# A change to a kernel

A Trainium2 kernel in raw Bass. Each change is traced through the code before it is run; then its result is given, and at the end why.

## The inputs

From the reference program:

~~~python
kernel_name = 'mk_flamingo_gated_d4_seqx_r8_903d22'
~~~

The reference program's inputs, by name, type and shape:

~~~text
x: float32 [32, 128, 128]
itok_S_0_31: int32 [128]
ctx_1024: float32 [32, 128, 128]
mask_1x1xSxS2_ik0: int32 [1, 1, 128, 128]
g_xattn: float32 [4]
g_ffn: float32 [4]
L0_ffn_phi_w: float32 [2048, 128]
L0_ffn_phi_b: float32 [2048]
L0_ffn_expert_w: float32 [64, 128, 128]
L0_ffn_expert_b: float32 [64, 128]
L1_xattn_Wq: float32 [128, 128]
L1_xattn_bq: float32 [128]
L1_xattn_Wk: float32 [128, 128]
L1_xattn_bk: float32 [128]
L1_xattn_Wv: float32 [128, 128]
L1_xattn_bv: float32 [128]
L1_xattn_Wo: float32 [128, 128]
L1_xattn_bo: float32 [128]
L1_ffn_centroids: float32 [16, 128]
L1_ffn_expert_biases: float32 [16]
L1_ffn_Wr: float32 [16, 128, 128]
L1_ffn_br: float32 [16, 128]
L1_ffn_Ws: float32 [2, 128, 128]
L1_ffn_bs: float32 [2, 128]
L2_ffn_gate_w: float32 [128, 8]
L2_ffn_w1: float32 [8, 128, 512]
L2_ffn_w2: float32 [8, 512, 128]
L3_xattn_Wq: float32 [128, 128]
L3_xattn_bq: float32 [128]
L3_xattn_Wk: float32 [128, 128]
L3_xattn_bk: float32 [128]
L3_xattn_Wv: float32 [128, 128]
L3_xattn_bv: float32 [128]
L3_xattn_Wo: float32 [128, 128]
L3_xattn_bo: float32 [128]
L3_ffn_gate_w: float32 [128, 8]
L3_ffn_gate_b: float32 [8]
L3_ffn_w1: float32 [8, 128, 512]
L3_ffn_b1: float32 [8, 512]
L3_ffn_w2: float32 [8, 512, 128]
L3_ffn_b2: float32 [8, 128]
~~~

## The kernel

This version passes the check below. Parts that the changes do not touch are left out, as marked.

~~~python
import numpy as np
from contextlib import ExitStack
import concourse.bass as bass
from concourse import mybir
F32 = mybir.dt.float32
F32R = mybir.dt.float32r
BF16 = mybir.dt.bfloat16
I32 = mybir.dt.int32
U32 = mybir.dt.uint32
ALU = mybir.AluOpType
ACT = mybir.ActivationFunctionType
AX = mybir.AxisListType
B, S, D = 32, 128, 128
GB = 4
# ... lines 15 to 21 left out
NX, FF = 8, 512
FC = FF // 128
CAP = 32
TOPK = 2
# ... lines 26 to 29 left out
    def link(self, ins):
        ins.then_inc(self.sem, 1)
        self.k += 1
        self.eng.wait_ge(self.sem, self.base + self.k)
# ... lines 34 to 41 left out
        self.per, self.n = per, n
# ... lines 43 to 56 left out
    def sb(self, name, shape, dt=F32):
        return self.ctx.enter_context(self.nc.sbuf_tensor(f"{self.name}_{name}", shape, dt))
# ... lines 59 to 65 left out
class Front:
    def __init__(self, st, p):
        self.st, self.p = st, p
# ... lines 69 to 93 left out
    def scalar(self, eng, n, u, counted=True):
# ... lines 95 to 98 left out
        nc.scalar.activation(self.xnT[u][:], self.ps[:], ACT.Copy).then_inc(self.xnT_ready, 1)
# ... lines 100 to 107 left out
        self.st, self.p = st, p
# ... lines 109 to 112 left out
        self.waited = st.sem("tail_waited")
# ... lines 114 to 142 left out
def over_groups(eng, body, steps=None, per=0):
# ... lines 144 to 152 left out
def over_groups_skewed(eng, body, steps=None, per=0):
# ... lines 154 to 167 left out
    for rows in (96, 64, 32):
# ... lines 169 to 171 left out
def stage_a(nc, p, d):
    PB = 16
    with Stage(nc, "A") as st:
# ... lines 175 to 196 left out
        def pick(eng, i, u, engine, copy):
# ... lines 198 to 200 left out
            for q, tok in enumerate(toks):
                eng.wait_ge(w_used, s0 + q + 1)
                stand(eng, w_waited[u])
                copy(wring[u][:, q, :], ctxT[:, bass.ds(tok, 1), :].rearrange("p a o -> p (a o)")).then_inc(w_ready[u], 1)
        @block.sync
        def _(sp):
# ... lines 207 to 212 left out
            for i, name in enumerate(("phi_b", "phi_b_slots")):
                for row in range(3):
                    sp.dma_start(raw[i][32 * row:32 * row + 1, :], d[name]).then_inc(raw_in[i], 16)
# ... lines 216 to 220 left out
        def _(g):
            for dst, src in ((graw[:, 0:4], d["g_xattn"]), (graw[:, 4:8], d["g_ffn"])):
                g.dma_start(dst, src.rearrange("(a n) -> a n", a=1).to_broadcast([128, 4])).then_inc(g_in, 16)
# ... lines 224 to 286 left out
        def _(a):
            a.wait_ge(g_in, 32)
            nc.scalar.activation(p.gate[:], graw[:], ACT.Tanh).then_inc(gate_ready, 1)
            for g in range(NG):
                a.wait_ge(xT_ps, g + 1)
                nc.scalar.activation(xnT[:, g * GB:(g + 1) * GB, :],
                                     front[g % 2][:].rearrange("p (a d) -> p a d", a=GB), ACT.Copy).then_inc(xT_ready, 1)
            a.wait_ge(tok_in, 16)
            a.wait_ge(ctx_in, 16)
            with a.Fori(0, S // PB // 2) as i:
                pick(a, i, 1, mybir.EngineType.Activation,
                     lambda dst, x: nc.scalar.activation(dst, x, ACT.Copy))
                for u in range(2):
                    k = i * 2 + u
                    a.wait_ge(y_ps, k + 1)
                    nc.scalar.activation(yT[:, :, bass.ds(k * PB, PB)],
                                         pos[u][:].rearrange("p (s b) -> p b s", s=PB), ACT.Copy).then_inc(y_out, 1)
        @block.tensor
        def _(t):
# ... lines 306 to 327 left out
            t.wait_ge(y_out, S // PB + 2)
# ... lines 329 to 334 left out
class SoftUnit:
    RING = 4
    def __init__(self, st, size, probs_used, phiT, bias3):
        self.st, self.size, self.ng = st, size, 512 // size
# ... lines 339 to 361 left out
    def vector(self, eng, k, w, prev):
# ... lines 363 to 370 left out
        nc.vector.tensor_tensor(self.grouped(w), lg, self.m[:, w % 2, :].unsqueeze(2)
                                .to_broadcast([128, self.ng, self.size]), ALU.subtract).then_inc(self.diff_done, 1)
# ... lines 373 to 386 left out
    def gpsimd(self, eng, k, w):
        e = self.grouped(w)
        eng.wait_ge(self.inverse_done, k + 1)
        self.st.nc.gpsimd.tensor_tensor(e, e, self.r[:, w % 2, :].unsqueeze(2)
                                        .to_broadcast([128, self.ng, self.size]), ALU.mult).then_inc(self.probs_ready, 1)
NQ = NE_L0 // 512
UG = GB * NQ
def stage_b1(nc, p, d, XtT):
    LAG = 3
    with Stage(nc, "B1") as st:
# ... lines 397 to 401 left out
        consts, acc_done = st.sem("consts"), st.sem("acc_done")
        block = st.block()
        @block.gpsimd
        def _(g):
            nc.gpsimd.memset(zero[:], 0.0).then_inc(consts, 1)
# ... lines 407 to 437 left out
        def _(t):
            credit(t, (probs_used, soft.RING))
            front.tensor(t, 0, 0)
            t.wait_ge(consts, 1)
# ... lines 442 to 464 left out
def stage_mid(nc, p, d, XtT, yn):
    NC = NE_L0 // 128
    with Stage(nc, "M") as st:
# ... lines 468 to 482 left out
        def _(g):
            g.wait_ge(var_ready, 1)
            nc.gpsimd.tensor_tensor(rs[:], mv[:, :, 1], p.mhalf[:, 0:NC], ALU.pow).then_inc(rs_ready, 1)
# ... lines 486 to 517 left out
        def _(t):
# ... lines 519 to 529 left out
            for q in range(4):
                t.wait_ge(back, q + 1)
                for c in range(4 * q, 4 * q + 4):
                    cols = slice((c % 4) * 128, (c % 4 + 1) * 128)
# ... lines 534 to 540 left out
def stage_b2(nc, p, d, yn, Yt):
    LAG = 3
    with Stage(nc, "B2") as st:
# ... lines 544 to 552 left out
        put, Yt_in = st.sem("put"), st.sem("Yt_in")
        block = st.block()
        @block.sync
        def _(sp):
            for a4 in range(4):
                sp.dma_start(scratch.rearrange("s (c a) h -> a s c h", a=4)[a4], yn[32 * a4:32 * a4 + 32, :, :])\
                    .then_inc(put, 16)
            sp.wait_ge(put, 64)
# ... lines 561 to 595 left out
        def _(a):
            credit(a, (front.xnT_ready, 1), (ct_moved, 2))
            front.scalar(a, 0, 0, False)
            def move(k, w):
                a.wait_ge(ct_ready, k + 1 + soft.RING)
                a.wait_ge(ct_used, k + 1)
                nc.scalar.activation(CT[w % 2][:], ct_ps[w % 2][:], ACT.Copy).then_inc(ct_moved, 1)
# ... lines 603 to 656 left out
def stage_attn(nc, p, d, name, gate, rope, first):
# ... lines 658 to 675 left out
    with Stage(nc, name) as st:
# ... lines 677 to 714 left out
        split_d = {k: [nc.dram_tensor(f"{name}_{k}split{u}", (2, 128, GD), F32, kind="Internal").ap() for u in range(2)]
                   for k in "qk"}
# ... lines 717 to 719 left out
        def free(a):
# ... lines 721 to 725 left out
        def _(sp):
            def load_ctx(n):
                sp.dma_start(cT[n % 2][:].rearrange("p (a d) -> p a d", a=GB), d["ctxT"][:, n * GB:(n + 1) * GB, :])\
                    .then_inc(s[f"c_in{n % 2}"], 16)
            load_ctx(0)
            sp.dma_start(W_all[:], d[f"{name}_W"]).then_inc(s["w_in"], 16)
            sp.dma_start(bias_all[:], d[f"{name}_b"]).then_inc(s["w_in"], 16)
            if rope:
                sp.dma_start(tab_all[:], d["rope"]).then_inc(s["w_in"], 16)
            sp.dma_start(bo[:], d[f"{name}_bo"].to_broadcast([128, 128])).then_inc(s["w_in"], 16)
            sp.dma_start(mi[:], d[f"{name}_mask"]).then_inc(s["w_in"], 16)
            load_ctx(1)
            def spread(n):
# ... lines 739 to 743 left out
                def put(k):
# ... lines 745 to 759 left out
            for n in range(NG):
                if n < 2:
                    sp.wait_ge(s["zeroed"], n + 1)
# ... lines 763 to 767 left out
        def _(g):
            def zero(u):
                if first:
                    nc.gpsimd.memset(p.KS[u][:].bitcast(F32), 0.0).then_inc(s["zeroed"], 1)
                else:
                    g.sem_inc(s["zeroed"], 1)
# ... lines 774 to 794 left out
        def _(v):
# ... lines 796 to 809 left out
            v.wait_ge(s["w_in"], 16 * NW)
# ... lines 811 to 813 left out
            def take(use, n):
# ... lines 815 to 817 left out
                if use == "x":
                    nc.vector.tensor_copy(xnT[:], bank[:]).then_inc(free(a), 1)
                elif use == "v":
# ... lines 821 to 830 left out
                    v.sem_inc(free(a), 1)
                else:
# ... lines 833 to 844 left out
                    ins.then_inc(free(a), 1)
                    if use[1:] or not rope:
                        v.wait_ge(free(a), a // 2 + 1)
# ... lines 848 to 855 left out
            def divide(b):
                n, cols = b // GB, slice((b % GB) * 128, (b % GB + 1) * 128)
# ... lines 858 to 862 left out
            def add_output(n):
# ... lines 864 to 866 left out
                nc.vector.scalar_tensor_tensor(xg, aux[a % 2][:].rearrange("p (a d) -> p a d", a=GB),
                                               p.gate[:, gate:gate + 1], xg, ALU.mult, ALU.add).then_inc(free(a), 1)
            def add_constant(n):
                a = turn_of["out", n]
                v.wait_ge(free(a), a // 2 + 1)
# ... lines 872 to 875 left out
            v.sem_inc(free(0), 1)
# ... lines 877 to 915 left out
        def _(a):
            def upper(k, n):
# ... lines 918 to 920 left out
                nc.scalar.activation(hi[k][:], t1[k][:], ACT.Copy).then_inc(s[k + "_hi"], 1)
# ... lines 922 to 930 left out
            def move(k):
# ... lines 932 to 934 left out
                nc.scalar.activation(PT[k % 3][:], pt[k % 2][:], ACT.Copy).then_inc(s["pt_moved"], 1)
# ... lines 936 to 949 left out
        def _(t):
            t.wait_ge(s["w_in"], 16 * NW)
            t.wait_ge(s["const_ready"], 1)
            nc.tensor.matmul(aux[0][:, 0:128], bvb[:], W["WoT"][:], start=True, stop=True).then_inc(s["aux_full"], 1)
            def put(use, n):
# ... lines 955 to 966 left out
                else:
                    if use == "q":
                        x = turn_of["x", n]
                        t.wait_ge(free(x), x // 2 + 1)
                    if use == "k":
                        t.wait_ge(s[f"c_in{u}"], 16 * (n // 2 + 1))
# ... lines 973 to 1040 left out
class Router:
    STEPS = 9
    def __init__(self, st, p, name, ne, over_chosen):
        self.st, self.p, self.name, self.ne, self.over_chosen = st, p, name, ne, over_chosen
# ... lines 1045 to 1055 left out
        self.waited, self.turn_waited = s("waited"), s("turn_waited")
        self.G_ready, self.GT_ps, self.GT_ready, self.G_used = s("G_ready"), s("GT_ps"), s("GT_ready"), s("G_used")
    def load(self, eng, d):
        eng.dma_start(self.W[:], d[self.name + "_rW"]).then_inc(self.in_, 16)
        eng.dma_start(self.b[:], d[self.name + "_rb"].to_broadcast([128, self.ne])).then_inc(self.in_, 16)
# ... lines 1061 to 1115 left out
    def scalar_turn(self, eng, n, u):
        eng.wait_ge(self.GT_ps, n + 1)
        k = GB * self.ne
        self.st.nc.scalar.activation(self.GT[u][0:k, :], self.ps[0:k, 128:256], ACT.Copy).then_inc(self.GT_ready, 1)
def stage_l1_ffn(nc, p, d):
    NO = NR // 2
    with Stage(nc, "F1") as st:
# ... lines 1123 to 1133 left out
        s = {k: st.sem(k) for k in ("w_in", "blk_in", "zeroed", "v_step", "ws_ready", "e_ready", "even_used", "odd_used",
# ... lines 1135 to 1137 left out
        def _(sp):
            sp.dma_start(Ws[:], d["L1F_WsT"]).then_inc(s["w_in"], 16)
            sp.dma_start(bs[64:65, :, :], d["L1F_bs"]).then_inc(s["w_in"], 16)
            rt.load(sp, d)
            sp.dma_start(WrT[:], d["L1F_WrT"]).then_inc(s["w_in"], 16)
            sp.wait_ge(s["zeroed"], 1)
            for j in range(GB):
                sp.dma_start(blk[j * NR:(j + 1) * NR, j * D:(j + 1) * D], d["L1F_br"]).then_inc(s["blk_in"], 16)
        @block.gpsimd
        def _(g):
            nc.gpsimd.memset(blk[:], 0.0).then_inc(s["zeroed"], 1)
# ... lines 1149 to 1162 left out
        def _(v):
# ... lines 1164 to 1169 left out
            v.wait_ge(s["w_in"], 48)
            v.wait_ge(s["zeroed"], 1)
# ... lines 1172 to 1231 left out
        def _(t):
            credit(t, (front.xn_used, 2), (front.xnT_used, 2), (s["odd_used"], 2))
            front.tensor(t, 0, 0)
            t.wait_ge(s["w_in"], 48)
            t.wait_ge(s["blk_in"], 64)
# ... lines 1237 to 1270 left out
def stage_l2_attn(nc, p, d):
    SCALE = float(np.sqrt(D // 16))
    with Stage(nc, "A2") as st:
# ... lines 1274 to 1348 left out
        def _(a):
            for t in range(NG + 1):
                if t < NG:
# ... lines 1352 to 1354 left out
                    nc.scalar.activation(xnT[t % 2][:], front[:], ACT.Copy).then_inc(s["xnT_ready"], 1)
                if t >= 1:
# ... lines 1357 to 1360 left out
                    for j in range(GB):
                        nc.scalar.activation(E[n % 2][:, j * 128:(j + 1) * 128], sc[n % 2][:, j * 128:(j + 1) * 128], ACT.Exp,
                                             bias=negm[:, n % 2, j:j + 1], scale=SCALE,
# ... lines 1364 to 1402 left out
def stage_l2_ffn(nc, p, d, gate):
    NP2 = B // 2
    SL = NX * CAP
# ... lines 1406 to 1410 left out
    with Stage(nc, "F2") as st:
# ... lines 1412 to 1415 left out
        w1, w2 = st.sb("w1", [128, NX, FF]), st.sb("w2", [128, NX, FC, 128])
# ... lines 1417 to 1419 left out
        iota, upper = st.sb("iota", [128, 2 * SL]), st.sb("upper", [128, 128])
# ... lines 1421 to 1423 left out
        work = [st.sb(f"work{i}", [128, S]) for i in range(RW)]
        PT = [st.sb(f"PT{i}", [128, S]) for i in range(RW)]
        MT = [st.sb(f"MT{i}", [128, S]) for i in range(RW)]
# ... lines 1427 to 1431 left out
        s = {k: st.sem(k) for k in (
            "w_in", "c_in", "v_step", "xn_ready", "xnT_ps", "xnT_ready", "logits", "diff", "exp", "probs", "probs_T",
            "rows", "mask_T", "chosen_ready", "ranked", "G_ready", "match_ready", "gathered", "xg_ready",
# ... lines 1435 to 1438 left out
        def _(sp):
            for dst, src in ((W[:], d["L2_gate_w"]), (upper[:], d["upper"]), (iota[:], d["iota"].to_broadcast([128, 2 * SL]))):
                sp.dma_start(dst, src).then_inc(s["c_in"], 16)
            sp.dma_start(w1[:], d["F2_w1"]).then_inc(s["w_in"], 16)
            sp.dma_start(w2[:], d["F2_w2"]).then_inc(s["w_in"], 16)
        @block.gpsimd
        def _(g):
            credit(g, (tail.rstd_done, 2))
            g.wait_ge(s["G_ready"], 1)
            for i in range(NP2):
                g.wait_ge(s["match_ready"], NP2 + i + 1)
                mi = match[i % 2][:].rearrange("p (a c) -> p a c", c=CAP)
                nc.gpsimd.tensor_tensor(mi, mi, G[:, i * 2 * NX:(i + 1) * 2 * NX].unsqueeze(2)
                                        .to_broadcast([128, 2 * NX, CAP]), ALU.mult).then_inc(s["weighted"], 1)
# ... lines 1453 to 1456 left out
        def _(v):
# ... lines 1458 to 1467 left out
            nc.vector.tensor_tensor(L[:], lg, m[:].unsqueeze(2).to_broadcast([128, B, NX]), ALU.subtract)\
# ... lines 1469 to 1472 left out
            nc.vector.tensor_tensor(L[:], L[:], m[:].unsqueeze(2).to_broadcast([128, B, NX]), ALU.mult)\
# ... lines 1474 to 1486 left out
            for i in range(RW):
                nc.vector.tensor_scalar(MT[i][:], work[i][:], -1.0, None, ALU.is_equal)
                ins = nc.vector.scalar_tensor_tensor(PT[i][:], work[i][:], -1.0, yb[0][:, i * 128:(i + 1) * 128],
                                                     ALU.is_equal, ALU.mult)
            ins.then_inc(s["rows"], 1)
# ... lines 1492 to 1494 left out
            v.wait_ge(s["ranked"], 1)
            v.wait_ge(s["chosen_ready"], 1)
            steps.link(nc.vector.tensor_tensor(slot[:], ob[1][:, 0:B * NX], chosen[:], ALU.mult))
            v.wait_ge(s["c_in"], 48)
            def find(k):
# ... lines 1500 to 1504 left out
                nc.vector.tensor_tensor(match[k % 2][:].rearrange("p (a c) -> p a c", c=CAP),
                                        iota[:].rearrange("p (a c) -> p a c", c=CAP),
                                        slot[:, i * 2 * NX:(i + 1) * 2 * NX].unsqueeze(2)
                                        .to_broadcast([128, 2 * NX, CAP]), ALU.is_equal).then_inc(s["match_ready"], 1)
# ... lines 1509 to 1535 left out
        def _(a):
            for n in range(NG):
# ... lines 1538 to 1540 left out
                nc.scalar.activation(rot[n % 2][:], hb[n % 2][:], ACT.Copy).then_inc(s["xnT_ready"], 1)
            a.wait_ge(s["diff"], 1)
            nc.scalar.activation(L[:], L[:], ACT.Exp).then_inc(s["exp"], 1)
            def take(i):
                a.wait_ge(s["gathered"], i + 1)
                nc.scalar.activation(xg[:, 2 * i:2 * i + 2, :], gb[i % 2][:].rearrange("p (a c) -> p a c", a=2), ACT.Copy)\
                    .then_inc(s["xg_ready"], 1)
            def take_turned(i):
# ... lines 1549 to 1551 left out
                nc.scalar.activation(WT[i % 2][:], gb[0][:], ACT.Copy).then_inc(s["WT_ready"], 1)
                a.wait_ge(s["y_turned"], i + 1)
                nc.scalar.activation(rot[i % 2][:], gb[1][:], ACT.Copy).then_inc(s["yT_ready"], 1)
# ... lines 1555 to 1568 left out
        def _(t):
            t.wait_ge(s["c_in"], 48)
# ... lines 1571 to 1590 left out
            t.wait_ge(s["rows"], 1)
            for k, rows in enumerate((MT, PT)):
                for i in range(RW):
                    ins = nc.tensor.transpose(yb[1][:, (k * RW + i) * 128:(k * RW + i + 1) * 128], rows[i][:], p.ident[:])
            ins.then_inc(s["mask_T"], 1)
            t.wait_ge(s["chosen_ready"], 1)
            nc.tensor.matmul(ob[1][:, 0:B * NX], upper[:], chosen[:], start=True, stop=True).then_inc(s["ranked"], 1)
# ... lines 1598 to 1639 left out
            def put_back(i):
# ... lines 1641 to 1643 left out
                for j in range(2):
                    for c in range(2):
                        cols = slice((2 * j + c) * 128, (2 * j + c + 1) * 128)
                        ins = nc.tensor.matmul(ob[i % 2][:, j * D:(j + 1) * D], WT[i % 2][:, cols], rot[i % 2][:, cols],
# ... lines 1648 to 1651 left out
            t.wait_ge(s["w_in"], 32)
# ... lines 1653 to 1660 left out
                if 1 <= q - PUT <= NP2:
                    put_back(q - PUT - 1)
                if 0 <= q - PUT < NP2:
                    turn(q - PUT)
def stage_l3_ffn(nc, p, d, name, gate, out):
    NT = B * TOPK * S // 128 + NX - 1
# ... lines 1667 to 1673 stand in the diff
        w1 = st.sb("w1", [128, NX, FF])
# ... lines 1675 to 1683 stand in the diff
        at = [0]
# ... lines 1685 to 1691 stand in the diff
        L, work = st.sb("L", [128, B, NX]), st.sb("work", [128, B, NX])
        mx = st.sb("mx", [128, 3, B])
        oh = st.sb("oh", [128, TOPK, B, NX])
        M16 = st.sb("M16", [128, B, NX], BF16)
        picked = st.sb("picked", [128, TOPK, B, NX])
        gates = st.sb("gates", [128, TOPK, B])
        gsc = st.sb("gsc", [128, TOPK, B])
# ... lines 1699 to 1703 left out
        base = st.sb("base", [128, 2 * NX])
        ecmp, ecnt, etab = st.sb("ecmp", [1, NT, NX - 1]), st.sb("ecnt", [1, NT]), st.sb("etab", [1, NT], I32)
        slot, sloti, parti = st.sb("slot", [128, NC]), st.sb("sloti", [128, NC], I32), st.sb("parti", [128, 2, NC], I32)
        part16 = st.sb("part16", [128, 2, NC], BF16)
        ohr = st.sb("ohr", [128, NC, 128], BF16)
        oht = st.sb("oht", [128, NC, NT], BF16)
# ... lines 1710 to 1716 stand in the diff
        hT = [st.sb(f"hT{u}", [128, FF]) for u in range(2)]
        ys = [st.sb(f"ys{i}", [128, D]) for i in range(RY)]
        yl = [ohr[:].rearrange("p c k -> p (c k)").bitcast(F32).rearrange("p (b d) -> p b d", d=D), xnall[:]]
        xb = st.bank("xT")
        hb = [st.bank(f"h{u}") for u in range(2)]
        tb = [st.bank(f"t{u}") for u in range(2)]
# ... lines 1723 to 1738 stand in the diff
        @block.sync
        def _(sp):
            for dst, src in ((rW[:], d[name + "_rW"]), (rb[:], d[name + "_rb"].to_broadcast([128, NX]))):
                sp.dma_start(dst, src).then_inc(s["r_in"], 16)
# ... lines 1743 to 1749 stand in the diff
            for j in range(GB):
# ... lines 1751 to 1766 stand in the diff
            for n in range(NG):
                sp.wait_ge(s["x_new"], n + 1)
                sp.dma_start(out[:, n * GB:(n + 1) * GB, :], xgroup(p, n)).then_inc(s["stored"], 16)
            sp.wait_ge(s["stored"], 16 * NG)
        @block.gpsimd
# ... lines 1772 to 1777 stand in the diff
            for q in range(NCH):
                cols = slice(q * CH, (q + 1) * CH)
                g.wait_ge(s["oht_ready"], q + 1)
                nc.gpsimd.tensor_tensor(val[:, cols, 1, :], oht[:, cols, :],
                                        place[:, cols].unsqueeze(2).to_broadcast([128, CH, NT]), ALU.mult)\
                    .then_inc(s["val_ready"], 1)
            def fetch(i):
                if i >= RG:
                    g.wait_ge(s["xT_ps"], i - RG + 1)
                g.indirect_dma_start(xg[i % RG][:], None, xn_d, bass.IndirectOffsetOnAxis(gidx[:, i:i + 1], 0))\
# ... lines 1788 to 1795 stand in the diff
                fetch(i)
            for i in range(NT):
                if i + RG < NT:
                    fetch(i + RG)
                if i >= 3:
                    bring(i - 3)
            for i in range(NT - 3, NT):
                bring(i)
            for n in range(NG):
                g.wait_ge(s["part_sum"], n + 1)
                g.wait_ge(s["scaled"], n + 1)
                cols = slice(n * GB, (n + 1) * GB)
                nc.gpsimd.tensor_tensor(xgroup(p, n), yl[0][:, cols, :], yl[1][:, cols, :], ALU.add).then_inc(s["x_new"], 1)
        @block.vector
        def _(v):
# ... lines 1811 to 1816 left out
            for e in range(NX):
                v.wait_ge(s["w1_hi"], e + 1)
                nc.vector.tensor_tensor(w1lo[:, e, :], w1[:, e, :], w1hi[:, e, :].bitcast(F32), ALU.subtract)\
                    .then_inc(s["w1_split"], 1)
            v.wait_ge(s["c_in"], 64)
            nc.vector.tensor_copy(strict16[:], strict[:])
            nc.vector.tensor_copy(iota16[:], iota)
            steps.link(nc.vector.tensor_copy(iotat16[:], iota_t))
            def across(t):
                return t.unsqueeze(2).to_broadcast([128, B, NX])
            v.wait_ge(s["r_in"], 32)
            v.wait_ge(s["logits"], NG)
            steps.link(nc.vector.tensor_tensor(L[:], ib[:, 0:B * NX].rearrange("p (b e) -> p b e", e=NX),
                                               rb[:].unsqueeze(1).to_broadcast([128, B, NX]), ALU.add))
            for c in range(TOPK):
                steps.link(nc.vector.tensor_reduce(mx[:, c, :], L[:], AX.X, ALU.max))
                steps.link(nc.vector.tensor_tensor(work[:], L[:], across(mx[:, c, :]), ALU.is_equal))
                steps.link(nc.vector.tensor_tensor(work[:], work[:], rev.unsqueeze(1).to_broadcast([128, B, NX]), ALU.mult))
                steps.link(nc.vector.tensor_reduce(mx[:, 2, :], work[:], AX.X, ALU.max))
                steps.link(nc.vector.tensor_tensor(oh[:, c, :, :], work[:], across(mx[:, 2, :]), ALU.is_equal))
                if c == 0:
                    steps.link(nc.vector.scalar_tensor_tensor(L[:], oh[:, 0, :, :], LOW, L[:], ALU.mult, ALU.add))
            nc.vector.tensor_tensor(M16[:], oh[:, 0, :, :], oh[:, 1, :, :], ALU.add).then_inc(s["M_ready"], 1)
            nc.vector.tensor_tensor(mx[:, 2, :], mx[:, 1, :], mx[:, 0, :], ALU.subtract).then_inc(s["diff"], 1)
            v.wait_ge(s["ranked"], 1)
            rank = tb[0]
            steps.link(nc.vector.tensor_copy(cnt[:], rank[:, B * NX:(B + 1) * NX]))
            steps.link(nc.vector.tensor_tensor(cmp[:], cnt[:].unsqueeze(2).to_broadcast([128, NX, 32]),
                                               steps128.unsqueeze(1).to_broadcast([128, NX, 32]), ALU.is_gt))
            steps.link(nc.vector.tensor_reduce(cnt[:], cmp[:], AX.X, ALU.add))
            sm = small[:, 0:2 * NX * NX].rearrange("p (a e) -> p a e", e=NX)
            steps.link(nc.vector.tensor_tensor(sm, tri.rearrange("p (a e) -> p a e", e=NX),
                                               cnt[:].unsqueeze(1).to_broadcast([128, 2 * NX, NX]), ALU.mult))
            steps.link(nc.vector.tensor_reduce(base[:], sm, AX.X, ALU.add))
            steps.link(nc.vector.tensor_tensor(work[:], rank[:, 0:B * NX].rearrange("p (b e) -> p b e", e=NX),
                                               base[:, 0:NX].unsqueeze(1).to_broadcast([128, B, NX]), ALU.add))
            steps.link(nc.vector.tensor_tensor(picked[:], oh[:], work[:].unsqueeze(1).to_broadcast([128, TOPK, B, NX]),
                                               ALU.mult))
            steps.link(nc.vector.tensor_reduce(slot[:].rearrange("p (c b) -> p c b", c=TOPK), picked[:], AX.X, ALU.add))
            steps.link(nc.vector.tensor_copy(sloti[:], slot[:]))
            nc.vector.tensor_scalar(parti[:, 0, :], sloti[:], 127, None, ALU.bitwise_and)
            steps.link(nc.vector.tensor_scalar(parti[:, 1, :], sloti[:], 7, None, ALU.arith_shift_right))
            steps.link(nc.vector.tensor_copy(part16[:], parti[:]))
            for q in range(NCH):
                cols = slice(q * CH, (q + 1) * CH)
                nc.vector.tensor_tensor(oht[:, cols, :], iotat16[:].unsqueeze(1).to_broadcast([128, CH, NT]),
# ... lines 1863 to 1871 stand in the diff
            steps.link(nc.vector.tensor_reduce(ecnt[:], ecmp[:], AX.X, ALU.add))
            nc.vector.tensor_copy(etab[:], ecnt[:]).then_inc(s["tab_ready"], 1)
            v.wait_ge(s["exp"], 1)
            steps.link(nc.vector.tensor_scalar(gates[:, 0, :], mx[:, 2, :], 1.0, None, ALU.add))
            steps.link(nc.vector.reciprocal(gates[:, 0, :], gates[:, 0, :]))
            steps.link(nc.vector.tensor_tensor(gates[:, 1, :], mx[:, 2, :], gates[:, 0, :], ALU.mult))
            nc.vector.tensor_scalar(gsc[:], gates[:], p.gate[:, gate:gate + 1], None, ALU.mult)
            steps.link(nc.vector.tensor_tensor(picked[:], oh[:], gates[:].unsqueeze(3).to_broadcast([128, TOPK, B, NX]),
                                               ALU.mult))
# ... lines 1881 to 1891 stand in the diff
                    v.wait_ge(s["h_ps"], i - 1)
                steps.link(nc.vector.tensor_copy(xhi[i % 2][:], xb[:, 0:128]))
                nc.vector.tensor_tensor(xlo[i % 2][:], xb[:, 0:128], xhi[i % 2][:].bitcast(F32), ALU.subtract)\
                    .then_inc(s["xs_ready"], 1)
            def move(i):
                v.wait_ge(s["turned"], i + 1)
# ... lines 1898 to 1907 left out
            for i in range(NT + 1):
                if i + 2 < NT:
# ... lines 1910 to 1923 left out
        def _(a):
            for n in range(NG):
# ... lines 1926 to 1928 left out
                nc.scalar.activation(xnT[n % 2][:], hb[n % 2][:], ACT.Copy).then_inc(s["xnT_ready"], 1)
                if n == 0:
                    a.wait_ge(s["w_in"], 16)
                nc.scalar.activation(w1hi[:, n, :], w1[:, n, :], ACT.Copy).then_inc(s["w1_hi"], 1)
            a.wait_ge(s["diff"], 1)
# ... lines 1934 to 1939 stand in the diff
                                     ACT.Copy).then_inc(s["GT_ready"], 1)
            def gelu(i):
                a.wait_ge(s["h_ps"], i + 1)
                if i >= 2:
                    a.wait_ge(s["turned"], i - 1)
                nc.scalar.activation(hs[i % 2][:], hb[i % 2][:], ACT.Gelu).then_inc(s["h_ready"], 1)
            def leave(i):
                a.wait_ge(s["y_ps"], i + 1)
                if i >= RY:
                    a.wait_ge(put[i % RY], 16 * (i // RY))
                nc.scalar.activation(ys[i % RY][:], yb[i % 2][:, 0:D], ACT.Copy).then_inc(s["y_out"], 1)
            for i in range(NT + 2):
                if i < NT:
# ... lines 1953 to 1955 left out
            for n in range(NG):
                a.wait_ge(yl_in[n], 32)
                for j in range(GB):
                    b = n * GB + j
                    ins = nc.scalar.activation(yl[1][:, b, :], yl[1][:, b, :], ACT.Copy,
                                               scale=gsc[:, 1, b:b + 1])
                ins.then_inc(s["scaled"], 1)
        @block.tensor
        def _(t):
            t.wait_ge(s["r_in"], 32)
# ... lines 1966 to 1980 left out
            t.wait_ge(s["M_ready"], 1)
            t.wait_ge(s["ones_set"], 2)
# ... lines 1983 to 1985 left out
            for b in range(B):
                ins = nc.tensor.matmul(rank[:, (b + 1) * NX:(B + 1) * NX].rearrange("p (b e) -> p b e", e=NX), ones16[:],
                                       M16[:, b:b + 1, :].to_broadcast([128, B - b, NX]), start=False, stop=(b == B - 1),
                                       skip_group_check=True)
            ins.then_inc(s["ranked"], 1)
# ... lines 1991 to 1996 stand in the diff
            ins.then_inc(s["who_ps"], 1)
            t.wait_ge(s["G_ready"], 1)
            for n in range(NG):
                dst = hb[n // GB][0:GB * NX, (n % GB) * 128:(n % GB + 1) * 128]
                ins = nc.tensor.transpose(dst, G[:, n * GB:(n + 1) * GB, :].rearrange("p b e -> p (b e)"), p.ident[:])
            ins.then_inc(s["GT_ps"], 1)
            t.wait_ge(s["GT_ready"], 2)
            t.wait_ge(s["blk_in"], 64)
            t.wait_ge(s["tab_ready"], 1)
            t.wait_ge(s["w2_in"], 16)
            t.wait_ge(s["w1_split"], NX)
            t.wait_ge(s["b1_moved"], 32)
# ... lines 2009 to 2013 left out
            def first(i, e):
# ... lines 2015 to 2018 left out
                hi = w1hi[:, bass.ds(e, 1), :].rearrange("p a f -> p (a f)")
                lo = w1lo[:, bass.ds(e, 1), :].rearrange("p a f -> p (a f)")
# ... lines 2021 to 2023 left out
                nc.tensor.matmul(dst, ones2[:], b1r[:, bass.ds(e, 1), :].rearrange("p a f -> p (a f)"),
# ... lines 2025 to 2033 left out
            def second(i, e):
# ... lines 2035 to 2037 left out
                for c in range(FC):
                    ins = nc.tensor.matmul(yb[i % 2][:, 0:D], hT[i % 2][:, c * 128:(c + 1) * 128],
                                           w2[:, bass.ds(e, 1), c * 128:(c + 1) * 128].rearrange("p a o -> p (a o)"),
# ... lines 2041 to 2050 left out
            for i in range(NT + 2):
                if i < NT and i % PER == 0:
                    k = min(PER, NT - i)
# ... lines 2054 to 2056 left out
                if i < NT:
                    first(i, expert[i])
                if i + 2 < NT:
                    turn_x(i + 2)
                if 1 <= i <= NT:
# ... lines 2062 to 2076 left out
def build(nc, d, out, layers=range(1, 9)):
    ctx = ExitStack()
    with ctx:
        p = P()
        def sb(name, shape, dt=F32, at=ctx):
            return at.enter_context(nc.sbuf_tensor(name, shape, dt))
# ... lines 2083 to 2115 left out
def attn_layouts(name, n, c, w, rope):
    wt = lambda k: n(w[f"{name}_xattn_W{k}"])
    bt = lambda k: n(w[f"{name}_xattn_b{k}"])
    rot = np.arange(D).reshape(H, 2, HD // 2)[:, ::-1].reshape(D)
    across = np.arange(D).reshape(NHG, NHG, HD).transpose(1, 0, 2).reshape(D)
    rows = {"q": across, "k": across, "v": np.arange(D), "o": np.arange(D)}
    return {f"{name}_W": c(np.stack([wt(k)[rows[k]].T for k in "qkvo"]
                                    + ([wt(k)[rot[across]].T for k in "qk"] if rope else []), axis=1)),
            f"{name}_b": c(np.stack([bt(k)[rows[k]] for k in "qkv"]
                                    + ([bt(k)[rot[across]] for k in "qk"] if rope else []), axis=1)),
            f"{name}_bo": c(bt("o").reshape(1, D))}
def rope_tables():
    half = HD // 2
    inv = (1.0 / 10000.0 ** (np.arange(half, dtype=np.float32) / half)).astype(np.float32)
    ang = np.arange(S, dtype=np.float32)[None, :] * inv[:, None]
    cos, sin = np.cos(ang).astype(np.float32), np.sin(ang).astype(np.float32)
    cos = np.tile(np.concatenate([cos, cos]), (H, 1))
    sin = np.tile(np.concatenate([-sin, sin]), (H, 1))
    sc = np.float32(HD ** -0.5)
    return {"rope": np.ascontiguousarray(np.stack([cos * sc, sin * sc, cos, sin], axis=1))}
def rank_tables(name):
    nt = B * TOPK * S // 128 + NX - 1
    e = np.arange(NX)
    return {"strict": np.triu(np.ones((S, S), np.float32), 1),
            f"{name}_consts": np.concatenate([np.arange(128), np.arange(nt), NX - e, 128 * np.arange(32),
# ... lines 2141 to 2147 stand in the diff
    return {
        "x": c(n(x).transpose(1, 0, 2)),
        "itok": c(n(itok_S_0_31).reshape(1, S)),
        "ctxT_rows": c(n(ctx_1024).transpose(0, 2, 1)),
        "g_xattn": c(n(g_xattn)), "g_ffn": c(n(g_ffn)),
        "phiT": c(n(w["L0_ffn_phi_w"]).T), "phi_b": c(n(w["L0_ffn_phi_b"]).reshape(1, -1)),
        "phiT_slots": c(n(w["L0_ffn_phi_w"]).reshape(NL, NP, D).transpose(2, 1, 0).reshape(D, -1)),
        "phi_b_slots": c(n(w["L0_ffn_phi_b"]).reshape(NL, NP).T.reshape(1, -1)),
        "expert_w": c(n(w["L0_ffn_expert_w"]).transpose(1, 0, 2)), "expert_b": c(n(w["L0_ffn_expert_b"])),
        "sel_expert": np.repeat(np.eye(NL, dtype=np.float32), NP, axis=1),
        "ident": np.eye(128, dtype=np.float32),
        "ctxT": c(n(ctx_1024).transpose(2, 0, 1)), "ctx": c(n(ctx_1024).transpose(1, 0, 2)),
        "L1_mask": np.tril(np.ones((S, S), np.int32)), "L3_mask": c(n(mask_1x1xSxS2_ik0).reshape(S, S)),
        "L1F_rW": c(n(w["L1_ffn_centroids"]).T), "L1F_rb": c(n(w["L1_ffn_expert_biases"]).reshape(1, NR)),
        "L1F_WrT": c(n(w["L1_ffn_Wr"]).transpose(2, 0, 1)), "L1F_br": c(n(w["L1_ffn_br"])),
        "L1F_WsT": c(n(w["L1_ffn_Ws"]).transpose(2, 0, 1)), "L1F_bs": c(n(w["L1_ffn_bs"]).reshape(1, 2, D)),
        "L2_gate_w": c(n(w["L2_ffn_gate_w"])),
        "upper": np.triu(np.ones((S, S), np.float32)),
        "iota": np.tile(np.arange(1, CAP + 1, dtype=np.float32), 2 * NX).reshape(1, 2 * NX * CAP),
        "F2_w1": c(n(w["L2_ffn_w1"]).transpose(1, 0, 2)),
        "F2_w2": c(n(w["L2_ffn_w2"]).reshape(NX, FC, 128, D).transpose(2, 0, 1, 3)),
        "F3_rW": c(n(w["L3_ffn_gate_w"])), "F3_rb": c(n(w["L3_ffn_gate_b"]).reshape(1, NX)),
        "F3_w1": c(n(w["L3_ffn_w1"]).transpose(1, 0, 2)),
        "F3_w2": c(n(w["L3_ffn_w2"]).reshape(NX, FC, 128, D).transpose(2, 0, 1, 3)),
# ... lines 2172 to 2175 left out
def kernel(**inputs):
# ... lines 2177 to 2180 left out
    d = {k: nc.dram_tensor(f"in_{k}", a.shape, mybir.dt.from_np(a.dtype), kind="ExternalInput").ap()
         for k, a in arrays.items()}
    out = nc.dram_tensor("out_x", (S, B, D), F32, kind="ExternalOutput").ap()
# ... lines 2184 to 2186 left out
~~~

## The check

Each version is built for the chip and then run in the instruction-level simulator with its race detector on. The run must end, and the outputs must be finite and agree with the reference within bounds. A version can fail by a data race, a semaphore race, a deadlock, NaN or inf, wrong values, a read of memory that it has not written, or a refusal by the build. The simulator fills memory that was never written with NaN and refuses most reads of bytes that still belong to an earlier tile. The race detector takes semaphore waits and drains, with what follows from them, as order. Queue order serves between TensorE's matmuls and transposes, except in the row-tile case below; on another engine it does not order a compute instruction's write after an earlier compute instruction's read, whatever the distance. It also counts as data races, when nothing orders them, two engines on one PSUM bank and 32-partition quadrant, reads included; two matmuls from different row tiles of one tiling mode into one bank and quadrant; and two Pool instructions in which different Q7 cores both read or both write the same 16 partitions, the cores being counted from each operand's start partition. A wait on an engine's compute instruction covers its earlier compute instructions. Most reads of SBUF or PSUM bytes last written under another tensor's name are refused, padding included.

## Change 1, to the kernel above

~~~diff
--- before.py
+++ after.py
@@ -1667,7 +1667,6 @@
     NC = TOPK * B
     ROWS = NC * S
     RG, RY = 6, 4
-    BIG = 4.0 * ROWS
     with Stage(nc, name) as st:
         xnall = st.sb("xnall", [128, B, D])
         xnT = [st.sb(f"xnT{u}", [128, GD]) for u in range(2)]
@@ -1675,9 +1674,9 @@
         w1hi, w1lo = (st.sb(f"w1{k}", [128, NX, FF], F32R) for k in ("hi", "lo"))
         w2 = st.sb("w2", [128, NX, FF])
         b1 = st.sb("b1", [NX, FF])
-        b1r = st.sb("b1r", [2, NX, FF], F32R)
+        b1r = st.sb("b1r", [128, NX, FF], F32R)
         b1hi, b1lo = (st.sb(f"b1{k}", [NX, FF], F32R) for k in ("hi", "lo"))
-        ones2 = st.sb("ones2", [2, 128], F32R)
+        ones2 = st.sb("ones2", [128, 128], F32R)
         blk = st.sb("blk", [GB * NX, GD])
         rW, rb = st.sb("rW", [128, NX]), st.sb("rb", [128, NX])
         consts = st.sb("consts", [128, 128 + NT + NX + 32 + 2 * NX * NX + NC + 2])
@@ -1685,7 +1684,7 @@
         def const(k):
             at[0] += k
             return consts[:, at[0] - k:at[0]]
-        iota, iota_t, rev, steps128, tri, place, pplus = (const(k) for k in (128, NT, NX, 32, 2 * NX * NX, NC, 1))
+        iota, iota_t, rev, steps128, tri, place, pplus, spare = (const(k) for k in (128, NT, NX, 32, 2 * NX * NX, NC, 1, 1))
         strict = st.sb("strict", [128, 128])
         strict16, ones16 = st.sb("strict16", [128, 128], BF16), st.sb("ones16", [128, 128], BF16)
         iota16, iotat16 = st.sb("iota16", [128, 128], BF16), st.sb("iotat16", [128, NT], BF16)
@@ -1710,7 +1709,7 @@
         val = st.sb("val", [128, NC, 2, NT], BF16)
         who, lost = st.sb("who", [128, 2, NT]), st.sb("lost", [128, NT])
         row = st.sb("row", [128, NT])
-        sidx, gidx = st.sb("sidx", [128, NT], U32), st.sb("gidx", [128, NT], U32)
+        sidx, gidx, lidx = (st.sb(k, [128, NT], U32) for k in ("sidx", "gidx", "lidx"))
         xg = [st.sb(f"xg{i}", [128, D]) for i in range(RG)]
         xhi, xlo = ([st.sb(f"x{k}{u}", [128, 128], F32R) for u in range(2)] for k in ("hi", "lo"))
         hs = [st.sb(f"hs{u}", [128, FF]) for u in range(2)]
@@ -1723,16 +1722,16 @@
         yb = [st.bank(f"y{u}") for u in range(2)]
         ib = st.bank("init")
         s = {k: st.sem(k) for k in (
-            "w_in", "w2_in", "r_in", "c_in", "blk_in", "zeroed", "ones_set", "b1_hi", "b1_lo", "b1_moved", "w1_hi", "w1_split",
+            "w_in", "w2_in", "r_in", "c_in", "blk_in", "zeroed", "ones_set", "b1_zeroed", "b1_hi", "b1_lo", "b1_moved", "w1_hi", "w1_split",
             "v_step", "xn_ready", "xn_kept", "xnT_ps", "xnT_ready", "logits", "diff", "exp", "G_ready", "GT_ps", "GT_ready",
-            "M_ready", "ranked", "tab_ready", "ohr_ready", "oht_ready", "val_ready", "who_ps", "idx_ready",
+            "M_ready", "ranked", "tab_ready", "ohr_ready", "oht_ready", "val_ready", "val_scaled", "who_ps", "idx_ready",
             "xT_ps", "xs_ready", "h_ps", "h_ready", "turned", "hT_ready", "y_ps", "y_out", "init_ps", "init_used",
             "part_sum", "scaled", "x_new", "stored")}
         xg_in = [st.sem(f"xg_in{i}") for i in range(RG)]
         put = [st.sem(f"put{i}") for i in range(RY)]
         yl_in = [st.sem(f"yl_in{n}") for n in range(NG)]
         xn_d = nc.dram_tensor(f"{name}_xn_rows", (B * S, D), F32, kind="Internal").ap()
-        y_d = nc.dram_tensor(f"{name}_y_rows", (ROWS, D), F32, kind="Internal").ap()
+        y_d = nc.dram_tensor(f"{name}_y_rows", (ROWS + S, D), F32, kind="Internal").ap()
         block = st.block()
         CH = 4
         NCH = NC // CH
@@ -1743,7 +1742,7 @@
             sp.dma_start(w1[:], d[name + "_w1"]).then_inc(s["w_in"], 16)
             sp.dma_start(consts[:, 0:consts.shape[1] - 2], d[name + "_consts"].to_broadcast([128, consts.shape[1] - 2]))\
                 .then_inc(s["c_in"], 16)
-            sp.dma_start(pplus, d[name + "_pplus"]).then_inc(s["c_in"], 16)
+            sp.dma_start(consts[:, consts.shape[1] - 2:], d[name + "_pplus"]).then_inc(s["c_in"], 16)
             sp.dma_start(strict[:], d["strict"]).then_inc(s["c_in"], 16)
             sp.dma_start(b1[:], d[name + "_b1_rows"]).then_inc(s["c_in"], 16)
             sp.wait_ge(s["zeroed"], 1)
@@ -1751,16 +1750,17 @@
                 sp.dma_start(blk[j * NX:(j + 1) * NX, j * D:(j + 1) * D], d[name + "_b2"]).then_inc(s["blk_in"], 16)
             for n in range(NG):
                 sp.wait_ge(s["xn_ready"], n + 1)
-                sp.dma_start(xn_d.rearrange("(b p) d -> p b d", b=B)[:, n * GB:(n + 1) * GB, :],
+                sp.dma_start(xn_d.rearrange("(p b) d -> p b d", b=B)[:, n * GB:(n + 1) * GB, :],
                              xnall[:, n * GB:(n + 1) * GB, :]).then_inc(s["xn_kept"], 16)
             sp.dma_start(w2[:], d[name + "_w2"].rearrange("p e c o -> p e (c o)")).then_inc(s["w2_in"], 16)
             sp.wait_ge(s["b1_hi"], 1)
+            sp.wait_ge(s["b1_zeroed"], 1)
             sp.wait_ge(s["b1_lo"], 1)
             for i, part in enumerate((b1hi, b1lo)):
                 sp.dma_start(b1r[i:i + 1].bitcast(F32), part[:].bitcast(F32)).then_inc(s["b1_moved"], 16)
             for i in range(RY):
                 sp.wait_ge(put[i], 16 * len(range(i, NT, RY)))
-            rows = y_d.rearrange("(c b p) d -> c p b d", c=TOPK, b=B)
+            rows = y_d[0:ROWS, :].rearrange("(p c b) d -> c p b d", c=TOPK, b=B)
             for n in range(NG):
                 for c in range(TOPK):
                     sp.dma_start(yl[c][:, n * GB:(n + 1) * GB, :], rows[c, :, n * GB:(n + 1) * GB, :]).then_inc(yl_in[n], 16)
@@ -1772,6 +1772,7 @@
         def _(g):
             nc.gpsimd.memset(blk[:], 0.0).then_inc(s["zeroed"], 1)
             nc.gpsimd.memset(ones2[:].bitcast(F32), 1.0).then_inc(s["ones_set"], 1)
+            nc.gpsimd.memset(b1r[:].bitcast(F32), 0.0).then_inc(s["b1_zeroed"], 1)
             nc.gpsimd.memset(ones16[:], 1.0).then_inc(s["ones_set"], 1)
             g.wait_ge(s["b1_hi"], 1)
             nc.gpsimd.tensor_tensor(b1lo[:], b1[:], b1hi[:].bitcast(F32), ALU.subtract).then_inc(s["b1_lo"], 1)
@@ -1788,8 +1789,8 @@
                     .then_inc(xg_in[i % RG], 16)
             def bring(i):
                 g.wait_ge(s["y_out"], i + 1)
-                g.indirect_dma_start(y_d, bass.IndirectOffsetOnAxis(sidx[:, i:i + 1], 0), ys[i % RY][:], None,
-                                     bounds_check=ROWS - 1, oob_is_err=False).then_inc(put[i % RY], 16)
+                g.indirect_dma_start(y_d, bass.IndirectOffsetOnAxis(sidx[:, i:i + 1], 0), ys[i % RY][:], None)\
+                    .then_inc(put[i % RY], 16)
             g.wait_ge(s["xn_kept"], 16 * NG)
             g.wait_ge(s["idx_ready"], 1)
             for i in range(RG):
@@ -1863,9 +1864,7 @@
                                         part16[:, 1, cols].unsqueeze(2).to_broadcast([128, CH, NT]), ALU.is_equal)\
                     .then_inc(s["oht_ready"], 1)
                 nc.vector.tensor_tensor(ohr[:, cols, :], iota16[:].unsqueeze(1).to_broadcast([128, CH, 128]),
-                                        part16[:, 0, cols].unsqueeze(2).to_broadcast([128, CH, 128]), ALU.is_equal)
-                v.wait_ge(s["oht_ready"], q + 1)
-                nc.vector.tensor_scalar(val[:, cols, 0, :], oht[:, cols, :], pplus, None, ALU.mult)\
+                                        part16[:, 0, cols].unsqueeze(2).to_broadcast([128, CH, 128]), ALU.is_equal)\
                     .then_inc(s["ohr_ready"], 1)
             steps.link(nc.vector.tensor_tensor(ecmp[:], iota_t[0:1].unsqueeze(2).to_broadcast([1, NT, NX - 1]),
                                                base[0:1, NX:2 * NX - 1].unsqueeze(1).to_broadcast([1, NT, NX - 1]), ALU.is_ge))
@@ -1881,11 +1880,14 @@
             nc.vector.tensor_tensor(G[:], picked[:, 0, :, :], picked[:, 1, :, :], ALU.add).then_inc(s["G_ready"], 1)
             v.wait_ge(s["who_ps"], 1)
             steps.link(nc.vector.tensor_copy(who[:], tb[1][:, 0:2 * NT].rearrange("p (a t) -> p a t", a=2)))
-            nc.vector.tensor_scalar(lost[:], who[:, 0, :], 0.0, BIG, ALU.is_equal, ALU.mult)
-            steps.link(nc.vector.scalar_tensor_tensor(row[:], who[:, 1, :], float(S), who[:, 0, :], ALU.mult, ALU.add))
-            steps.link(nc.vector.scalar_tensor_tensor(row[:], lost[:], -1.0, row[:], ALU.add, ALU.add))
+            nc.vector.tensor_scalar(lost[:], who[:, 0, :], 0.0, None, ALU.is_equal)
+            steps.link(nc.vector.scalar_tensor_tensor(row[:], who[:, 0, :], float(NC), who[:, 1, :], ALU.mult, ALU.add))
+            steps.link(nc.vector.scalar_tensor_tensor(row[:], lost[:], spare, row[:], ALU.mult, ALU.add))
+            steps.link(nc.vector.tensor_scalar(row[:], row[:], -float(NC), None, ALU.add))
             steps.link(nc.vector.tensor_copy(sidx[:], row[:]))
-            nc.vector.tensor_scalar(gidx[:], sidx[:], B * S - 1, None, ALU.bitwise_and).then_inc(s["idx_ready"], 1)
+            nc.vector.tensor_scalar(lidx[:], sidx[:], B - 1, None, ALU.bitwise_and)
+            steps.link(nc.vector.tensor_scalar(gidx[:], sidx[:], 1, (S - 1) * B, ALU.logical_shift_right, ALU.bitwise_and))
+            nc.vector.tensor_tensor(gidx[:], gidx[:], lidx[:], ALU.bitwise_or).then_inc(s["idx_ready"], 1)
             def split_x(i):
                 v.wait_ge(s["xT_ps"], i + 1)
                 if i >= 2:
@@ -1934,6 +1936,10 @@
             nc.scalar.activation(mx[:, 2, :], mx[:, 2, :], ACT.Exp).then_inc(s["exp"], 1)
             a.wait_ge(s["c_in"], 64)
             nc.scalar.activation(b1hi[:], b1[:], ACT.Copy).then_inc(s["b1_hi"], 1)
+            for q in range(NCH):
+                cols = slice(q * CH, (q + 1) * CH)
+                a.wait_ge(s["oht_ready"], q + 1)
+                nc.scalar.activation(val[:, cols, 0, :], oht[:, cols, :], ACT.Copy, scale=pplus).then_inc(s["val_scaled"], 1)
             a.wait_ge(s["GT_ps"], 1)
             for u in range(2):
                 nc.scalar.activation(GT[:, u * GB:(u + 1) * GB, :], hb[u][0:GB * NX, :].rearrange("p (n t) -> p n t", t=128),
@@ -1991,6 +1997,7 @@
             for q in range(NCH):
                 t.wait_ge(s["ohr_ready"], q + 1)
                 t.wait_ge(s["val_ready"], q + 1)
+                t.wait_ge(s["val_scaled"], q + 1)
                 for c in range(q * CH, (q + 1) * CH):
                     ins = nc.tensor.matmul(tb[1][:, 0:2 * NT], ohr[:, c, :], val[:, c, :, :].rearrange("p a t -> p (a t)"),
                                            start=(c == 0), stop=(c == NC - 1))
@@ -2141,7 +2148,7 @@
                                               (128 * (e[None, :] < e[:, None])).reshape(-1),
                                               (e[None, :] <= e[:, None]).reshape(-1),
                                               np.arange(TOPK * B)]).astype(np.float32).reshape(1, -1),
-            f"{name}_pplus": np.arange(1, S + 1, dtype=np.float32).reshape(S, 1)}
+            f"{name}_pplus": np.stack([np.arange(1, S + 1), TOPK * B * S + TOPK * B + np.arange(S)], axis=1).astype(np.float32)}
 def layouts(x, itok_S_0_31, ctx_1024, mask_1x1xSxS2_ik0, g_xattn, g_ffn, **w):
     c = np.ascontiguousarray
     n = lambda a: np.asarray(a)
~~~

### Trace

1. The diff, in order.
 - `BIG` goes.
 - `b1r` and `ones2` grow from 2 to 128 partitions.
 - `spare` names the last column of `consts`.
 - `lidx` is added.
 - Semaphores `b1_zeroed` and `val_scaled` are added.
 - `y_d` gets `ROWS + S` rows.
 - The `pplus` DMA fills two columns.
 - `xn_d` becomes `(p b)`, `y_d` becomes `(p c b)`.
 - SP waits for `b1_zeroed`; Pool zeroes `b1r`.
 - `bring` loses its bounds check.
 - The `val[..., 0, :]` product moves from Vector to Scalar.
 - The index arithmetic is rewritten.
 - TensorE waits for `val_scaled`.
 - The host table `pplus` becomes `[S, 2]`.

2. Bias operand. Who writes rows 2 to 127 of `b1r`? Pool does: `memset(b1r[:].bitcast(F32), 0.0)` increments `b1_zeroed`. SP waits for 1 before its DMAs into rows 0 and 1, and TensorE waits for `b1_moved` 32. Zero and copy are therefore ordered before the matmul. `ones2` is 1.0 on 128 rows, so the product is hi + lo + 126 zeros. `ones_set` still receives two increments, and the wait for 2 covers both memsets. The per-partition bytes of `b1r` and `ones2` do not grow, since fewer partitions still reserve all 128; `lidx` adds 71 × 4 = 284 bytes.

3. Constants. The widths 128 + NT + NX + 32 + 128 + NC fill `consts` up to width − 2. `pplus` is column width − 2 and `spare` width − 1. The DMA `consts[:, consts.shape[1] - 2:]` is [128, 2], as is the stacked host array. `c_in` still reaches 64 from consts, pplus, strict and b1. Vector waited for 64 long before using `spare`; Scalar waits for 64 before `b1hi`, hence before `scale=pplus`.

4. Moved product. Do Scalar and Pool collide in `val`? They write planes 0 and 1 of the third axis, which are disjoint bytes; both only read `oht` after `oht_ready` q + 1. TensorE waits for `ohr_ready`, `val_ready` and `val_scaled`, each at q + 1: 1 at q = 0, 8 at q = 7, 16 at q = 15. `scale` is a [128,1] fp32 pointer, which the Trainium skill's ScalarE activation page allows, and the bf16 products 1 to 128 are exact. Vector's removed `v.wait_ge(s["oht_ready"], q + 1)` served only the removed instruction.

5. Deadlock. Could the new Scalar loop block Vector before `oht_ready`? Vector reaches that loop after `logits`, `w1_hi` and `ranked`. Scalar has already issued its NG activations of `xnT` and `w1hi` and passed `diff`, which Vector signals before `ranked`. `b1_hi` also precedes the loop, so Pool can go on. TensorE gives `GT_ps` only after the `who` matmuls, and Scalar waits for it only after its sixteen products. No cycle appears.

6. Index values. NC = 64, B = 32, ROWS = 8192. For token p, choice c, sample b, `who` gives p + 1 and 32c + b. Then 64(p + 1) + 32c + b − 64 = 64p + 32c + b, which is the `(p c b)` row. For p = 0, c = 0, b = 0 it is 0; for p = 64, c = 1, b = 3 it is 4131; for the last it is 8191. For 4131, `lidx` is 3; 4131 >> 1 = 2065, masked with 4064 it is 2048, and the OR gives 2051 = 64·32 + 3, the `(p b)` row of `xn_d`.

7. Empty slots. `who` is 0, 0, so the row is 0 + (8256 + p) − 64 = 8192 + p, at most 8319, inside 8320 rows. The gather index stays at most 4095, so `xg` receives real rows. The spare indices in one scatter are distinct, because p is the partition. The spare rows are never read: the load takes `y_d[0:ROWS, :]`.

8. Vector order. Each `row` update is linked. `lost` is unlinked, but the link on the following instruction covers it. `lidx` reads `sidx` after a link, and the next link on `gidx` covers `lidx` before the OR. The final increment `idx_ready` covers `sidx` as well. Shift and AND are both bit operations on U32; the raw-bit description in the Trainium skill's DVE scalar-operand page makes them exact.

9. Is one spare row written by two scatters in flight? NT = 71, and at least 64 tiles hold tokens. The leftover tiles are wholly empty, so two of them next to each other would both write rows 8192 to 8319. `bring(i)` waits for `y_out` i + 1; Scalar's `put[i % RY]` wait, through `y_out`, orders it only after scatter i − 4. Scatters i and i − 1 have no wait between them, and the skill's DMA page says queue order does not complete writes in order. Before the change these rows were dropped by the bounds check. So this is a new overlap in DRAM whenever nearby tiles have empty slots. The contents are unused, so no value depends on it.

10. Would that overlap be reported? The target named in the instruction is all of `y_d` in both versions, and consecutive scatters of the passing version were just as unordered on that whole tensor. A report therefore needs the checker to resolve individual runtime indices; the printed lines do not decide that. The suspicion stays open as a possible data race.

11. Store and reload. SP waits for every `put` total before loading `y_d`, so all 8192 live rows have landed. `xn_kept` 16·NG still precedes the first fetch. Both layouts are used consistently.

12. Weighing. Values, coverage, semaphores and operand legality all close. The riskiest new access is the repeated write of spare rows by nearby scatters; nothing reads it, and `y_d[0:ROWS, :]` keeps it away from the result. A pass is the likelier forecast, with a DRAM race on those rows as the main alternative.

Verdict before the run: it passes the check (chance of passing: 62 in 100).

### Result

The version failed with a data race.

~~~text
RaceCondition: Single-core race (core 0)
WRITE(F3_y_rows) without proper synchronization with prior op WRITE(F3_y_rows) that updates F3_put2 to 224, but this WRITE only waited on F3_put2 >= 208. Both are SDMA packets (numbered per (queue, engine) ring, over the whole run, in the order their producers registered them): prior is packet #120 on SWDGE queue 0 (qPoolDynamic) engine 11; current is packet #126 on SWDGE queue 0 (qPoolDynamic) engine 11: same ring (engine 11), but no packet from #120 up to (not including) #126 carries DMB or WB, and a bit on the later packet itself orders nothing before it. Remedy: DMB or WB on the earlier pa [cut]
Prior Instruction I-22535 :  PL DMACopy out=[dt.float32@F3_y_rows_set:[[128, 8320], [1, 128]]] in=[dt.float32@F3_ys2_set:[[128, 128], [1, 128]], dt.uint32@F3_sidx_set+54:[[71, 128], [1, 1]], R[Pool_last_index_22533]] queue=qPoolDynamic mode=Copy oob_is_err=True cce_op=AluOpType.bypass single_packet=False ant_dge_precooked=False  update:S[F3_put2]+=16
Current Instruction I-22559 :  PL DMACopy out=[dt.float32@F3_y_rows_set:[[128, 8320], [1, 128]]] in=[dt.float32@F3_ys1_set:[[128, 128], [1, 128]], dt.uint32@F3_sidx_set+57:[[71, 128], [1, 1]], R[Pool_last_index_22557]] queue=qPoolDynamic mode=Copy oob_is_err=True cce_op=AluOpType.bypass single_packet=False ant_dge_precooked=False  update:S[F3_put1]+=16
~~~

## Trying a fix

Step 9 found it. `F3_sidx_set+54` and `+57` are scatters 54 and 57; scatter 54 takes `F3_put2` to 16·14 = 224, while 57 inherits only `leave(54)`'s wait for 208. Both write shared spare rows. Giving every tile its own 128 spare rows removes the overlap.

~~~diff
--- before.py
+++ after.py
@@ -1732,5 +1732,5 @@
         yl_in = [st.sem(f"yl_in{n}") for n in range(NG)]
         xn_d = nc.dram_tensor(f"{name}_xn_rows", (B * S, D), F32, kind="Internal").ap()
-        y_d = nc.dram_tensor(f"{name}_y_rows", (ROWS + S, D), F32, kind="Internal").ap()
+        y_d = nc.dram_tensor(f"{name}_y_rows", (ROWS + NT * S, D), F32, kind="Internal").ap()
         block = st.block()
         CH = 4
@@ -1884,5 +1884,6 @@
             steps.link(nc.vector.scalar_tensor_tensor(row[:], who[:, 0, :], float(NC), who[:, 1, :], ALU.mult, ALU.add))
             steps.link(nc.vector.scalar_tensor_tensor(row[:], lost[:], spare, row[:], ALU.mult, ALU.add))
-            steps.link(nc.vector.tensor_scalar(row[:], row[:], -float(NC), None, ALU.add))
+            steps.link(nc.vector.scalar_tensor_tensor(lost[:], iota_t, float(S), lost[:], ALU.mult, ALU.mult))
+            steps.link(nc.vector.scalar_tensor_tensor(row[:], row[:], -float(NC), lost[:], ALU.add, ALU.add))
             steps.link(nc.vector.tensor_copy(sidx[:], row[:]))
             nc.vector.tensor_scalar(lidx[:], sidx[:], B - 1, None, ALU.bitwise_and)
~~~

An empty slot p of tile i now goes to 8192 + 128i + p, at most 17279 of 17280 rows, exact in fp32, so no two scatters share a row. Live rows add zero. The mask keeps gather indices below 4096, and the added step is linked on both sides. SBUF does not grow. The remaining risks are one more Vector step count and a later fault that the stop at scatter 57 hid; both look small. Chance of passing: 88 in 100.

The patched version passed the check.

The run confirms that separate spare rows per tile end the reported overlap, and no later fault showed; the patched version was not run on a chip. The patch cures the fault and adds no wait between scatters; the only new wait is the Vector one inside the added `steps.link`. It gives up 8960 more rows of `y_d` and one more linked Vector instruction. The larger `y_d` and the new row arithmetic were tested only together. Another place to mend is `bring`: with `bounds_check=ROWS - 1, oob_is_err=False` kept there, the indices from 8192 up would be dropped as before. That was not run.

## Why change 1 failed

Two scatters that write one DRAM row need a completion wait between them, even on one ring of one engine: there a later packet's write comes after an earlier packet's read, but not after its write. The Trainium skill's DMA page says so, and the message reports the missing order between the two writes. Before change 1, `BIG` lifted the index of every empty slot past `bounds_check=ROWS - 1`, so such rows were dropped.

The hazard is real on a chip, but only in rows that `y_d[0:ROWS, :]` never loads, so by the code no output would change there (not run).

The trace in hindsight. Step 9 reached the cause. Step 10 then let it go with "consecutive scatters of the passing version were just as unordered on that whole tensor" and left the checker's view open. That same fact decides the matter. If the checker took each scatter as all of `y_d`, the passing kernel would have failed, so it must be looking at the rows actually written, and the new rows coincide. The patched version bears this out: its scatters have no more waits, only different rows. Step 12 ranked a pass above this without settling it.

Step 9 took two wholly empty tiles as its example; its words "whenever nearby tiles have empty slots" also cover the reported pair. 8192 assignments need at least 64 tiles of 128, so tiles 54 and 57 lie in the used range. They are likely the partly filled last tiles of two experts, with empty slots in the same high partitions. The count of wholly empty tiles can be anything from 0 to 7.

To carry over. When a change replaces dropped out-of-bounds scatter rows with a real dump area, check that scatters which can be in flight together get different dump rows, or put a completion wait between them, even if nothing reads those rows. If the passing kernel already has unordered scatters on the same tensor, conclude that the check looks at the rows written and compare those.
